# A change to a kernel

A Trainium2 kernel in raw Bass for eight cores. Each change is traced through the code before it is run; then its result is given, and at the end why.

## The inputs

From the reference program:

~~~python
kernel_name = 'mk_adaln_d1_jaxref_1024_f83685'
def setup_inputs(seed: int = 0):
    np.random.seed(seed)
    _w = jnp.asarray
    def _L0_attn_setup():
        import jax, jax.numpy as jnp
        import numpy as np
        B, S, D_IN = (4, 2048, 1024)
        D_Q = D_K = D_V = 1024
        key = jax.random.key(seed)
        ks = jax.random.split(key, 6)
        s = lambda d: 1.0 / np.sqrt(d)
        return {'x': jax.random.normal(ks[0], (B, S, D_IN), dtype=jnp.float32), 'Wk': jax.random.normal(ks[1], (D_K, D_IN), dtype=jnp.float32) * s(D_IN), 'Wq': jax.random.normal(ks[2], (D_Q, D_IN), dtype=jnp.float32) * s(D_IN), 'Wv': jax.random.normal(ks[3], (D_V, D_IN), dtype=jnp.float32) * s(D_IN), 'Wa': jax.random.normal(ks[4], (D_Q, D_K), dtype=jnp.float32) * s(D_K), 'Wb': jax.random.normal(ks[5], (D_V, D_V), dtype=jnp.float32) * s(D_V)}
    _L0_attn_in = _L0_attn_setup()
    def _L0_ffn_setup():
        import jax, jax.numpy as jnp
        import numpy as np
        BITS = 8
        LORA_RANK = 16
        LORA_ALPHA = 32
        SCALING = LORA_ALPHA / LORA_RANK
        def fake_quant_weight(w, bits=BITS):
            qmax = 2.0 ** (bits - 1) - 1
            scale = jnp.max(jnp.abs(w)) / qmax
            wq = jnp.clip(jnp.round(w / scale), -qmax - 1, qmax) * scale
            return w + jax.lax.stop_gradient(wq - w)
        def qat_lora_linear(x, W, b, A, B):
            Wq = fake_quant_weight(W)
            base = jnp.einsum('bsi,oi->bso', x, Wq) + b
            lora = jnp.einsum('bsr,or->bso', jnp.einsum('bsi,ri->bsr', x, A), B)
            return base + SCALING * lora
        key = jax.random.key(seed)
        ks = jax.random.split(key, 9)
        d, f = (1024, 4096)
        s_in = 1.0 / np.sqrt(d)
        s_ff = 1.0 / np.sqrt(f)
        return {'hidden_states': jax.random.normal(ks[0], (4, 2048, d), jnp.float32), 'W_fc': jax.random.normal(ks[1], (f, d), jnp.float32) * s_in, 'b_fc': jnp.zeros((f,), jnp.float32), 'A_fc': jax.random.normal(ks[2], (LORA_RANK, d), jnp.float32) * s_in, 'B_fc': jnp.zeros((f, LORA_RANK), jnp.float32), 'W_proj': jax.random.normal(ks[3], (d, f), jnp.float32) * s_ff, 'b_proj': jnp.zeros((d,), jnp.float32), 'A_proj': jax.random.normal(ks[4], (LORA_RANK, f), jnp.float32) * s_ff, 'B_proj': jnp.zeros((d, LORA_RANK), jnp.float32)}
    _L0_ffn_in = _L0_ffn_setup()
    _L0_c = _w((lambda *s: np.random.randn(*s).astype(np.float32) * 0.05)(4, 1024))
    _L0_wmod = _w((lambda *s: np.random.randn(*s).astype(np.float32) * 0.05)(1024, 6 * 1024) * (1024 ** -0.5))
    _d = {
        "L0_attn_x": _L0_attn_in["x"],
        "L0_attn_Wk": _L0_attn_in["Wk"],
        "L0_attn_Wq": _L0_attn_in["Wq"],
        "L0_attn_Wv": _L0_attn_in["Wv"],
        "L0_attn_Wa": _L0_attn_in["Wa"],
        "L0_attn_Wb": _L0_attn_in["Wb"],
        "L0_ffn_W_fc": _L0_ffn_in["W_fc"],
        "L0_ffn_b_fc": _L0_ffn_in["b_fc"],
        "L0_ffn_A_fc": _L0_ffn_in["A_fc"],
        "L0_ffn_B_fc": _L0_ffn_in["B_fc"],
        "L0_ffn_W_proj": _L0_ffn_in["W_proj"],
        "L0_ffn_b_proj": _L0_ffn_in["b_proj"],
        "L0_ffn_A_proj": _L0_ffn_in["A_proj"],
        "L0_ffn_B_proj": _L0_ffn_in["B_proj"],
        "L0_c": _L0_c,
        "L0_wmod": _L0_wmod,
    }
    _x0 = _d["L0_attn_x"]
    _d["L0_attn_x"] = jax.random.normal(jax.random.fold_in(jax.random.key(seed), 1), (4, 4096, 1024), dtype=_x0.dtype)
    del _x0
    return _d
~~~

## The kernel

This version passes the check below. Parts that the changes do not touch are left out, as marked.

~~~python
import numpy as np
import ml_dtypes
import concourse.bass as bass
import concourse.mybir as mybir
from concourse.bass_utils import run_bass_kernel_spmd
from concourse.alu_op_type import AluOpType as OP
from contextlib import ExitStack
F32 = mybir.dt.float32
BF16 = mybir.dt.bfloat16
AF = mybir.ActivationFunctionType
AX = mybir.AxisListType
S, OWN, D, FF, R = 4096, 2048, 1024, 4096, 16
NCH = 8
# ... lines 14 to 68 stand in the diff
    "outv", "outd0", "outd1",
)
def build():
    nc = bass.Bass("TRN2", target_bir_lowering=False, dynamic_dma_scratch_size=4096)
    def dram(name, shape, dt, kind):
        return nc.dram_tensor(name, shape, dt, kind=kind).ap()
    def din(name, shape, dt=F32):
        return dram(name, shape, dt, "ExternalInput")
    x_in = din("x_in", [S, D])
    ccol_in = din("ccol_in", [128, 8])
# ... lines 79 to 85 stand in the diff
    wpjT_in = din("wpjT_in", [FF, D])
    bfc_in = din("bfc_in", [128, 32])
# ... lines 88 to 91 left out
    x1_hbm = dram("x1_sc", [OWN, D], F32, "Internal")
    q_hbm = dram("q_sc", [NQT, 128, NCH, 128], BF16, "Internal")
# ... lines 94 to 96 left out
    am_hbm = dram("am_sc", [128, 2], F32, "Internal")
    es = ExitStack()
    def sb(name, cols, dt=F32):
        return es.enter_context(nc.sbuf_tensor(name, [128, cols], dt))
    KF = sb("KF", 32768, BF16)
    VT = sb("VT", 32768, BF16)
# ... lines 103 to 109 stand in the diff
    QS = sb("QS", 2048, BF16)
    idb = sb("idb", 128, BF16)
# ... lines 112 to 118 left out
    mv = sb("mv", 64)
    std1 = sb("std1", 32)
    rstd1 = sb("rstd1", 32)
# ... lines 122 to 127 left out
    amr = sb("amr", 2)
    amg = sb("amg", 2)
    inv = sb("inv", 2)
# ... lines 131 to 141 stand in the diff
    ga_bc = BC[:, 0:1024]
# ... lines 143 to 149 stand in the diff
    bpjB = MA[:, 1024:1536].bitcast(BF16)
    l1 = MA[:, 1536:1792].bitcast(BF16)
# ... lines 152 to 168 left out
    def bank(b):
        return PS[:, b * 512:(b + 1) * 512]
    def bankT(b):
        return PS[:, b * 512:(b + 1) * 512].bitcast(BF16)
    pE = PS[:, 0:2048]
    pO = PS[:, 2048:3072]
# ... lines 175 to 181 stand in the diff
        return wmod_in[kc * 128:(kc + 1) * 128, c0:c0 + 1024]
    def w_src(k):
# ... lines 184 to 187 left out
    def w_dst(k):
        if k < 32:
            ic, fq = k // 4, k % 4
            return wfq_hbm[ic * 128:(ic + 1) * 128, fq * 1024:(fq + 1) * 1024]
        return wpq_hbm[(k - 32) * 128:(k - 31) * 128, :]
    def src_of(kind, k):
# ... lines 194 to 196 left out
            return x_in[k * 128:(k + 1) * 128, :]
        if kind in ("am", "qz"):
# ... lines 199 to 208 stand in the diff
            e.dma_start(out=ccol[:], in_=ccol_in).then_inc(sm["ld0"], 16)
# ... lines 210 to 219 stand in the diff
            for s in range(4):
                e.wait_ge(sm["qs%d" % s], 16 * 8)
            e.dma_start(out=QS[:, 0:1024], in_=q_hbm[0]).then_inc(sm["ql0"], 16)
            for i in range(NQT):
                if i + 1 < NQT:
                    if i >= 1:
                        e.wait_ge(sm["sB"], i)
# ... lines 227 to 240 stand in the diff
            kf3 = KF[:].rearrange("p (i f) -> p i f", i=8)
            def wf_load(j):
# ... lines 243 to 251 left out
            e.wait_ge(sm["qz2"], 64)
# ... lines 253 to 259 left out
            e.dma_start(out=gbb_bc, in_=bpj_in.to_broadcast([128, D])).then_inc(sm["gbl"], 16)
            wf_load(2)
            fx_load(2)
            wf_load(3)
# ... lines 264 to 271 stand in the diff
            for j in range(4):
                e.dma_start(out=vt3[:, j * 8:(j + 1) * 8, :], in_=wp3[:, j * 8:(j + 1) * 8, :]
                            ).then_inc(sm["wp%d" % j], 16)
            for tb in range(4):
                for tt in range(4):
# ... lines 277 to 285 left out
                    if tb < 3:
                        if tt == 0:
                            e.wait_ge(sm["x1s%d" % (tb + 1)], 64)
                        fx_load(kt + 4)
        @blk.gpsimd
# ... lines 291 to 309 stand in the diff
                    if t >= 1:
                        e.wait_ge(sm["x1s%d" % ((t - 1) // 4)], 16 * ((t - 1) % 4 + 1))
# ... lines 312 to 328 stand in the diff
                        qk += 1
            e.wait_ge(sm["gbs"], 2)
# ... lines 331 to 346 left out
        def _(e):
            def mac(k):
# ... lines 349 to 363 left out
            def col_evict(seg):
                e.wait_ge(sm["mpe"], seg + 1)
                e.tensor_scalar(out=cols[SEG[seg]][:], in0=bank(BTB)[:, 0:8],
                                scalar1=1.0 if SEG[seg] in ("ca", "cb") else 0.0,
                                scalar2=None, op0=OP.add).then_inc(sm["mev"], 1)
            def gate_evict(seg, nself):
                e.wait_ge(sm["mpe"], seg + 1)
                e.tensor_copy(out=ga_bc, in_=pO).then_inc(sm["gmx"], 1)
                e.wait_ge(sm["gmx"], 3 * nself - 2)
                e.scalar_tensor_tensor(out=acc[seg % 2], in0=ga_bc, scalar=-1.0, in1=ga_bc,
                                       op0=OP.mult, op1=OP.max).then_inc(sm["gmx"], 1)
                e.tensor_scalar(out=ga_bc, in0=ga_bc, scalar1=0.0, scalar2=2.0, op0=OP.is_ge,
                                op1=OP.mult)
                e.wait_ge(sm["gmx"], 3 * nself - 1)
                e.tensor_scalar(out=acc[seg % 2], in0=acc[seg % 2], scalar1=0.25, scalar2=None, op0=OP.max
                                ).then_inc(sm["gmx"], 1)
                e.wait_ge(sm["gmx"], 3 * nself)
                e.scalar_tensor_tensor(out=ga_bc, in0=ga_bc, scalar=-1.0, in1=acc[seg % 2],
                                       op0=OP.add, op1=OP.mult).then_inc(sm["mev"], 1)
            def cast(kind, c, dst):
                n = PLACE[(kind, c)]
# ... lines 385 to 419 stand in the diff
                o = (k % 2) * 12
                e.bn_stats(out=bst[:, o:o + 6], in_=stg(n)[:, 0:512])
                e.bn_stats(out=bst[:, o + 6:o + 12], in_=stg(n)[:, 512:1024]
                           ).then_inc(sm["bns"], 1)
                e.wait_ge(sm["bns"], k + 1)
                e.bn_aggr(out=mv[:, 2 * k:2 * k + 2], in_=bst[:, o:o + 12]).then_inc(sm["lnv"], 1)
            def ln_apply(k):
# ... lines 427 to 442 stand in the diff
                    i_ = e.tensor_scalar(out=R3[:, (b % 2) * 4096 + ic * 512:
                                                (b % 2) * 4096 + (ic + 1) * 512],
                                         in0=kf(0, ic, b * 512, 512),
                                         scalar1=cols["ca"][:, ic:ic + 1],
# ... lines 447 to 461 stand in the diff
                e.tensor_reduce(out=amt[:, k:k + 1], in_=stg(n), axis=AX.X, op=OP.max,
                                apply_absolute_value=True).then_inc(sm["amx"], 1)
            def quant1(k):
                n = PLACE[("qz", k)]
                st_wait(e, n)
                e.tensor_scalar(out=stg(n), in0=stg(n), scalar1=inv[:, k // 32:k // 32 + 1],
                                scalar2=MAGIC, op0=OP.mult, op1=OP.add).then_inc(sm["qz1"], 1)
            def scales():
                e.wait_ge(sm["amx"], 64)
                for m in range(2):
                    e.tensor_reduce(out=amr[:, m:m + 1], in_=amt[:, m * 32:(m + 1) * 32],
                                    axis=AX.X, op=OP.max).then_inc(sm["amr"], 1)
# ... lines 474 to 495 left out
                        e.tensor_copy(out=dst, in_=stg(n)[:, 0:w]).then_inc(sm["lora"], 1)
# ... lines 497 to 519 left out
            def sums(t):
                c, m = (t % 2) * 8, (t % 2) * 8
                e.wait_ge(sm["expB"], t + 1)
                e.scalar_tensor_tensor(out=lcol[:, c + 2:c + 3], in0=lcol[:, c:c + 1],
                                       scalar=mcol[:, m + 4:m + 5], in1=lcol[:, c + 1:c + 2],
                                       op0=OP.mult, op1=OP.add).then_inc(sm["linv"], 1)
# ... lines 526 to 528 left out
            def evict_a(i, g):
# ... lines 530 to 536 stand in the diff
                    sums(i - 1)
                for _j in range(AMAX_A[i]):
                    amax(ak)
                    ak += 1
                for _j in range(QUANT_A[i]):
                    quant1(qk)
# ... lines 543 to 558 stand in the diff
                for _j in range(MACS[i]):
                    mac(mk)
# ... lines 561 to 567 left out
                e.wait_ge(sm["sB"], i + 1)
# ... lines 569 to 571 left out
                e.tensor_tensor(out=mcol[:, m + 1:m + 2], in0=mcol[:, m:m + 1],
                                in1=mcol[:, m + 2:m + 3], op=OP.min).then_inc(sm["nm"], 1)
                e.wait_ge(sm["nm"], 3 * i + 2)
                e.tensor_tensor(out=mcol[:, m + 3:m + 4], in0=mcol[:, m + 1:m + 2],
                                in1=mcol[:, m:m + 1], op=OP.subtract).then_inc(sm["nm"], 1)
# ... lines 577 to 582 stand in the diff
            head_rows(14)
            def ff_norm(kt):
# ... lines 585 to 587 left out
                e.tensor_scalar(out=QS[:, (kt % 2) * 1024:(kt % 2 + 1) * 1024],
                                in0=ST[:, (kt % 2) * 1024:(kt % 2 + 1) * 1024],
                                scalar1=mv2[:, 2 * kt:2 * kt + 1], scalar2=rstd2[:, kt:kt + 1],
                                op0=OP.subtract, op1=OP.mult).then_inc(sm["fxn"], 1)
            def ff_evict(kt):
# ... lines 593 to 596 left out
                for ic in range(8):
                    o = ic * 512 + tt * 128
                    i_ = e.tensor_scalar(out=h2(tb)[:, o:o + 128],
# ... lines 600 to 602 left out
                                         op0=OP.mult, op1=OP.add)
                i_.then_inc(sm["fh2"], 1)
# ... lines 605 to 610 stand in the diff
            ff_norm(0)
# ... lines 612 to 618 left out
            e.tensor_tensor(out=gbb_bc, in0=gbs_bc, in1=gbb_bc, op=OP.mult).then_inc(sm["gbs"], 1)
# ... lines 620 to 652 left out
        def _(e):
            e.wait_ge(sm["ld0"], 48)
            e.activation(out=scol[:], in_=ccol[:], func=AF.Silu).then_inc(sm["silu"], 1)
            def cast(kind, c, dst):
                n = PLACE[(kind, c)]
# ... lines 658 to 690 stand in the diff
            def queries(n):
                oc = n % 8
                e.wait_ge(sm["qmm"], n + 1)
                if n >= 4:
# ... lines 695 to 710 stand in the diff
                e.activation(out=alphaT[:, o:o + 1024], in_=bankT(BTA), func=AF.Copy
# ... lines 712 to 724 stand in the diff
                e.wait_ge(sm["pv"], i + 1)
# ... lines 726 to 728 left out
                e.activation(out=ah, in_=pO, func=AF.Copy, scale=lcol[:, c + 3:c + 4]
                             ).then_inc(sm["ahv"], 1)
            qk = 0
# ... lines 732 to 783 left out
        def _(e):
            def mm(out, lhsT, rhs, k, n):
                return e.matmul(out=out, lhsT=lhsT, rhs=rhs, start=(k == 0), stop=(k == n - 1))
# ... lines 787 to 790 left out
            for c in range(8):
                e.wait_ge(sm["wa"], c + 1)
                e.wait_ge(sm["wq"], c + 1)
                for g in range(8):
                    i_ = t2(g, c)
# ... lines 796 to 817 stand in the diff
                    i_ = e.matmul(out=bank(BTB)[:, ic:ic + 1],
                                  lhsT=acc[seg % 2][:, ic * 128:(ic + 1) * 128],
                                  rhs=ones[:, 0:1], start=True, stop=True)
                i_.then_inc(sm["mpe"], 1)
            def mod_gate(seg):
                e.wait_ge(sm["mac"], 8 * (seg + 1))
                for h in range(2):
                    i_ = e.matmul(out=bank(BO + h), lhsT=ones[:],
# ... lines 826 to 871 stand in the diff
                    e.wait_ge(sm["hown"], b + 1)
                if n >= 4:
                    e.wait_ge(sm["qev"], n - 3)
                for ic in range(8):
                    i_ = mm(bank(n % 4), m_sb[:, ic * 1024 + oc * 128:ic * 1024 + (oc + 1) * 128],
# ... lines 877 to 890 stand in the diff
                    for jb in range(4):
                        i_ = mm(bank(jb), QS[:, p * 1024 + oc * 128:p * 1024 + (oc + 1) * 128],
                                kf(half, oc, jb * 512, 512), oc, 8)
                if part == 3:
                    i_.then_inc(sm["sB" if half else "sA"], 1)
            def flip(alpha, g, sem):
# ... lines 897 to 900 left out
                i_.then_inc(sm[sem], 1)
            def values(i, j0, j1):
                for jc in range(j0, j1):
                    for vc in range(2):
                        i_ = mm(bank(BO + vc), alphaT[:, jc * 128:(jc + 1) * 128],
                                VT[:, jc * 1024 + vc * 512:jc * 1024 + (vc + 1) * 512], jc, 32)
                if j1 == 32:
                    i_.then_inc(sm["pv"], 1)
# ... lines 909 to 921 left out
            e.wait_ge(sm["qev"], 32)
            e.wait_ge(sm["kfe"], 16)
            for i in range(NQT):
# ... lines 925 to 955 stand in the diff
                e.wait_ge(sm["expA"], i + 1)
                if i == 0:
                    e.wait_ge(sm["kfe"], 32)
                for part in range(4):
                    scores(i, 1, part)
# ... lines 961 to 969 stand in the diff
            def ff_tokens(kt):
# ... lines 971 to 1063 left out
def kernel(L0_attn_x, L0_attn_Wk, L0_attn_Wq, L0_attn_Wv, L0_attn_Wa, L0_attn_Wb,
           L0_ffn_W_fc, L0_ffn_b_fc, L0_ffn_A_fc, L0_ffn_B_fc, L0_ffn_W_proj,
           L0_ffn_b_proj, L0_ffn_A_proj, L0_ffn_B_proj, L0_c, L0_wmod):
    def f32(a):
        return np.ascontiguousarray(np.asarray(a, dtype=np.float32))
# ... lines 1069 to 1072 left out
    lora = np.zeros((4, 128, 1024), np.float32)
    for j in range(4):
        for ic in range(8):
# ... lines 1076 to 1083 left out
    lora[3, 0:R, :] = b_pjB.T
    common = {
# ... lines 1086 to 1092 stand in the diff
        "wpjT_in": f32(np.asarray(L0_ffn_W_proj).T),
        "bfc_in": f32(np.asarray(L0_ffn_b_fc).reshape(32, 128).T),
# ... lines 1095 to 1114 left out
~~~

## The check

Each version is built for the chip and then run in the instruction-level simulator with its race detector on. The run must end, and the outputs must be finite and agree with the reference within bounds. A version can fail by a data race, a semaphore race, a deadlock, NaN or inf, wrong values, a read of memory that it has not written, or a refusal by the build. The simulator fills memory that was never written with NaN and refuses most reads of bytes that still belong to an earlier tile.

## Change 1, to the kernel above

~~~diff
--- before.py
+++ after.py
@@ -14,55 +14,84 @@
 NQT = 16
 NKT = 32
 MAGIC = 12582912.0
+SEG = ("sa", "ca", "ga", "sb", "cb", "gb")
+SEG_COL = {"sa": 0, "ca": 1, "ga": 2, "sb": 3, "cb": 4, "gb": 5}
+MACS = [8, 0, 8, 8, 8] + [0] * 11
+AMAX_A = [0, 0, 3, 3, 3, 4, 4, 4, 4] + [0] * 7
+AMAX_B = [0, 0, 2, 2, 2, 9, 8, 8, 8] + [0] * 7
+QUANT_A = [0] * 10 + [2, 2, 2, 2, 2, 2]
+QUANT_B = [0] * 9 + [6, 8, 8, 8, 8, 8, 6]
+I_FIN = 9
+NQO = 6
 LOADS = []
 FREED = []
-def _stage(kind, k, sem):
+SLOT = []
+def _stage(kind, k, sem, count, slot):
     LOADS.append((kind, k))
-    FREED.append((sem, k + 1))
+    FREED.append((sem, count))
+    SLOT.append(slot)
+def _wm(k, ring):
+    _stage("wm", k, "mac", k + 1, len(LOADS) % ring)
+def _x(k):
+    _stage("x", k, "xnp" if k % 2 else "xn", k // 2 + 1, len(LOADS) % 8)
 for _c in range(8):
-    _stage("wa", _c, "wa")
-    _stage("wq", _c, "wq")
+    _stage("wa", _c, "wa", _c + 1, len(LOADS) % 8)
+    _stage("wq", _c, "wq", _c + 1, len(LOADS) % 8)
 for _c in range(8):
-    _stage("wk", _c, "wk")
+    _stage("wk", _c, "wk", _c + 1, len(LOADS) % 8)
+    if _c % 2 == 1:
+        _x(_c // 2)
+for _k in range(16):
+    _wm(_k, 8)
+    if _k % 4 == 3:
+        _x(4 + _k // 4)
+for _k in range(8, 32):
+    _x(_k)
+N_X = len(LOADS)
 for _k in range(8):
-    _stage("wm", _k, "mac")
+    _wm(16 + _k, 4)
 for _c in range(8):
-    _stage("wv", _c, "wv")
-    _stage("wb", _c, "wb")
-for _k in range(8, 24):
-    _stage("wm", _k, "mac")
-for _k in range(32):
-    _stage("x", _k, "xn")
+    _stage("wb", _c, "wb", _c + 1, len(LOADS) % 4)
+for _c in range(8):
+    _stage("wv", _c, "wv", _c + 1, len(LOADS) % 4)
 N_START = len(LOADS)
-for _k in range(24, 48):
-    _stage("wm", _k, "mac")
-for _k in range(64):
-    _stage("am", _k, "amx")
-for _k in range(4):
-    _stage("lo", _k, "lora")
-for _k in range(64):
-    _stage("qz", _k, "qz2")
+RING = (0, 1, 2, 3, 8, 9)
+_n = {"wm": 24, "am": 0, "qz": 0}
+def _fill(kind, count):
+    for _ in range(count):
+        k = _n[kind]
+        sem = {"wm": "mac", "am": "amx", "qz": "qz2"}[kind]
+        _stage(kind, k, sem, k + 1, RING[(len(LOADS) - N_START) % 6])
+        _n[kind] = k + 1
+N_IT = []
+for _i in range(NQT):
+    _fill("am", AMAX_A[_i])
+    _fill("qz", QUANT_A[_i])
+    if _i == I_FIN:
+        for _k in range(4):
+            _stage("lo", _k, "lora", _k + 1, RING[(len(LOADS) - N_START) % 6])
+    if _i >= 2:
+        _fill("wm", MACS[_i])
+    _fill("am", AMAX_B[_i])
+    _fill("qz", QUANT_B[_i])
+    N_IT.append(len(LOADS))
 PLACE = {what: n for n, what in enumerate(LOADS)}
-NST = 4
-SEG = ("ga", "sa", "ca", "sb", "cb", "gb")
-SEG_COL = {"sa": 0, "ca": 1, "ga": 2, "sb": 3, "cb": 4, "gb": 5}
-MACS = [8, 8, 8] + [0] * 13
-AMAX_A = [0, 0, 0, 3, 3, 3, 3, 3, 3] + [0] * 7
-AMAX_B = [0, 0, 0, 9, 9, 9, 9, 10] + [0] * 8
-QUANT_A = [0] * 9 + [1, 1, 1, 1, 0, 0, 0]
-QUANT_B = [0] * 8 + [4, 8, 8, 8, 8, 8, 8, 8]
-I_MOD = 3
-I_FIN = 8
+BEFORE, USES = [], []
+for _m in range(len(LOADS)):
+    _same = [j for j in range(_m) if SLOT[j] == SLOT[_m]]
+    BEFORE.append(_same[-1] if _same else None)
+    USES.append(len(_same) + 1)
 SEMS = (
-    "ld0", "kset", "silu", "st0", "st1", "st2", "st3",
+    "ld0", "kset", "silu", "st0", "st1", "st2", "st3", "st4", "st5", "st6", "st7", "st8", "st9",
     "wa", "wq", "wk", "wv", "wb", "mac", "mpe", "mev", "gbst",
-    "t2mm", "t2d", "t2a", "mmm", "md", "ma", "vmm", "vev",
-    "bns", "lnv", "lstd", "rstd", "xn", "xtr", "kfe", "hown", "qmm", "qev",
+    "t2mm", "t2a", "mmm", "ma", "vmm", "vev",
+    "bns", "lnv", "lstd", "rstd", "xn", "xnp", "xtr", "kfe", "hown", "qmm", "qev",
     "qs0", "qs1", "qs2", "qs3", "ql0", "ql1",
     "sA", "sB", "mA", "nm", "expA", "expB", "corr", "resc", "linv",
     "trA", "trB", "tAe", "tBe", "pv", "ahv", "aht", "ahe", "op", "x1v", "ln2",
     "xr", "x1s0", "x1s1", "x1s2", "x1s3",
-    "gmx", "amx", "amr", "amst", "amg", "fin", "lora", "qz1", "qz2", "qf0", "qf1", "qp0", "qp1",
+    "gmx", "amx", "amr", "amst", "amg", "fin", "lora", "qz1", "qz2",
+    "qf0", "qf1", "qf2", "qf3", "qf4", "qf5", "qp0", "qp1", "qp2", "qp3", "qp4", "qp5",
     "std2", "rs2", "wf0", "wf1", "wf2", "wf3", "wf4", "wf5", "wf6", "wf7",
     "wp0", "wp1", "wp2", "wp3", "gbl", "gbs", "fx0", "fx1", "fxn", "ftr", "fh2",
     "l1mm", "l1e", "fc", "gelu", "l2mm", "l2e", "pj", "pjm", "rl0", "rl1", "radd",
@@ -79,7 +108,7 @@
     wmod_in = din("wmod_in", [D, 6 * D])
     wk_in = din("wk_in", [D, D])
     wq_in = din("wq_in", [D, D])
-    wv_in = din("wv_in", [D, D])
+    wv_in = din("wv_in", [8, 128, 1024])
     wa_in = din("wa_in", [D, D])
     wbT_in = din("wbT_in", [D, D])
     wfcT_in = din("wfcT_in", [D, FF])
@@ -103,7 +132,7 @@
     R2 = sb("R2", 8192, BF16)
     R1 = sb("R1", 8192, BF16)
     R3 = sb("R3", 8192, BF16)
-    ST = sb("ST", NST * 1024)
+    ST = sb("ST", 4096)
     XR = sb("XR", 1024)
     MA = sb("MA", 2048)
     BC = sb("BC", 2304)
@@ -131,11 +160,15 @@
     inv2 = sb("inv2", 2)
     qsc = sb("qsc", 2)
     def stg(n):
-        s = n % NST
-        return ST[:, s * 1024:(s + 1) * 1024]
+        t = SLOT[n]
+        if t < 4:
+            return ST[:, t * 1024:(t + 1) * 1024]
+        if t < 8:
+            return R1[:, (t - 4) * 2048:(t - 3) * 2048].bitcast(F32)
+        return R3[:, (t - 8) * 2048:(t - 7) * 2048].bitcast(F32)
     wa_sb, wq_sb = VT[:, 16384:24576], VT[:, 24576:32768]
     wk_sb, t2_sb = KF[:, 16384:24576], KF[:, 24576:32768]
-    wb_sb, wv_sb = VT[:, 0:8192], R3[:]
+    wb_sb, wv_sb = R3[:], R1[:]
     m_sb, wvb = R2[:], R1[:]
     alphaA, alphaB, alphaT = R2[:, 0:2048], R2[:, 2048:4096], R2[:, 4096:8192]
     acc = [MA[:, 0:1024], MA[:, 1024:2048]]
@@ -143,7 +176,8 @@
     amb = BC[:, 0:256]
     ah = BC[:, 1024:1536].bitcast(BF16)
     ahT = BC[:, 1536:2048].bitcast(BF16)
-    qout = [MA[:, 0:512].bitcast(BF16), MA[:, 512:1024].bitcast(BF16)]
+    qout = [MA[:, 0:512].bitcast(BF16), MA[:, 512:1024].bitcast(BF16)] + [
+        R3[:, 4096 + j * 1024:4096 + (j + 1) * 1024] for j in range(4)]
     afc = BC[:, 0:512].bitcast(BF16)
     bfcB = BC[:, 512:1024].bitcast(BF16)
     apj = BC[:, 2048:2304].bitcast(BF16)
@@ -175,7 +209,7 @@
     BO, BTA, BTB = 4, 6, 7
     sm = {n: es.enter_context(nc.semaphore("s_" + n)) for n in SEMS}
     def st_wait(e, n):
-        e.wait_ge(sm["st%d" % (n % NST)], 16 * (n // NST + 1))
+        e.wait_ge(sm["st%d" % SLOT[n]], 16 * USES[n])
     def seg_src(k):
         seg, kc = SEG[k // 8], k % 8
         c0 = SEG_COL[seg] * 1024
@@ -199,10 +233,18 @@
             return w_src(k)
         if kind == "lo":
             return lora_in[k]
-        w = {"wa": wa_in, "wq": wq_in, "wk": wk_in, "wv": wv_in, "wb": wbT_in}[kind]
+        if kind == "wv":
+            return wv_in[k]
+        w = {"wa": wa_in, "wq": wq_in, "wk": wk_in, "wb": wbT_in}[kind]
         return w[k * 128:(k + 1) * 128, :]
     def qstore_sem(k):
-        return "q%s%d" % ("f" if k < 32 else "p", k % 2)
+        return "q%s%d" % ("f" if k < 32 else "p", k % NQO)
+    def qstore_count(k):
+        return sum(1 for j in range(0 if k < 32 else 32, k + 1) if j % NQO == k % NQO)
+    def all_stored(e, ks):
+        for j in range(NQO):
+            e.wait_ge(sm[qstore_sem(max(k for k in ks if k % NQO == j))],
+                      16 * qstore_count(max(k for k in ks if k % NQO == j)))
     with nc.Block() as blk:
         @blk.sync
         def _(e):
@@ -210,10 +252,12 @@
             e.dma_start(out=idb[:], in_=idb_in).then_inc(sm["ld0"], 16)
             e.dma_start(out=bfc[:], in_=bfc_in).then_inc(sm["ld0"], 16)
             def load(n):
-                if n >= NST:
-                    e.wait_ge(sm[FREED[n - NST][0]], FREED[n - NST][1])
+                if BEFORE[n] is not None:
+                    e.wait_ge(sm[FREED[BEFORE[n]][0]], FREED[BEFORE[n]][1])
+                if SLOT[n] >= 8 and BEFORE[n] is None:
+                    e.wait_ge(sm["vmm"], 16)
                 e.dma_start(out=stg(n), in_=src_of(*LOADS[n])
-                            ).then_inc(sm["st%d" % (n % NST)], 16)
+                            ).then_inc(sm["st%d" % SLOT[n]], 16)
             for n in range(N_START):
                 load(n)
             n = N_START
@@ -227,14 +271,10 @@
                     p = (i + 1) % 2
                     e.dma_start(out=QS[:, p * 1024:(p + 1) * 1024], in_=q_hbm[i + 1]
                                 ).then_inc(sm["ql%d" % p], 16)
-                k = MACS[i] + AMAX_A[i] + AMAX_B[i] + QUANT_A[i] + QUANT_B[i]
-                if i == I_FIN:
-                    k += 4
-                for _j in range(k):
+                while n < N_IT[i]:
                     load(n)
                     n += 1
-            e.wait_ge(sm["qf0"], 16 * 16)
-            e.wait_ge(sm["qf1"], 16 * 16)
+            all_stored(e, range(32))
             e.wait_ge(sm["sB"], NQT)
             e.wait_ge(sm["hown"], 4)
             wf3 = wfq_hbm.rearrange("(i p) f -> p i f", p=128)
@@ -264,8 +304,7 @@
             fx_load(3)
             for j in range(4, 8):
                 wf_load(j)
-            e.wait_ge(sm["qp0"], 16 * 16)
-            e.wait_ge(sm["qp1"], 16 * 16)
+            all_stored(e, range(32, 64))
             e.wait_ge(sm["pv"], NQT)
             wp3 = wpq_hbm.rearrange("(h p) o -> p h o", p=128)
             vt3 = VT[:].rearrange("p (h o) -> p h o", h=32)
@@ -291,19 +330,45 @@
         def _(e):
             e.memset(ones[:], 1.0)
             e.memset(epsc[:], 1e-5).then_inc(sm["kset"], 1)
+            def ln_apply(k):
+                n = PLACE[("x", k)]
+                st_wait(e, n)
+                e.wait_ge(sm["rstd"], k + 1)
+                if k == 17:
+                    e.wait_ge(sm["t2mm"], 16)
+                e.tensor_scalar(out=VT[:, k * 1024:(k + 1) * 1024], in0=stg(n),
+                                scalar1=mv[:, 2 * k:2 * k + 1], scalar2=rstd1[:, k:k + 1],
+                                op0=OP.subtract, op1=OP.mult).then_inc(sm["xnp"], 1)
+            for k in range(1, 11, 2):
+                ln_apply(k)
             for n in range(32):
+                if n % 4 == 0 and 11 + n // 2 < 27:
+                    ln_apply(11 + n // 2)
                 b, oc, s = n // 8, n % 8, n % 4
                 e.wait_ge(sm["qev"], n + 1)
                 e.dma_start(out=q_hbm[b * 4:(b + 1) * 4, :, oc, :].rearrange("a p q -> p a q"),
                             in_=QS[:, s * 512:(s + 1) * 512].rearrange("p (a q) -> p a q", a=4)
                             ).then_inc(sm["qs%d" % s], 16)
+            for k in range(27, 32, 2):
+                ln_apply(k)
+            def cast(kind, c, dst):
+                n = PLACE[(kind, c)]
+                st_wait(e, n)
+                e.tensor_copy(out=dst[:, c * 1024:(c + 1) * 1024], in_=stg(n)
+                              ).then_inc(sm[kind], 1)
+            e.wait_ge(sm["qmm"], 32)
+            for c in range(8):
+                cast("wb", c, wb_sb)
+            e.wait_ge(sm["xn"], 16)
+            for c in range(8):
+                cast("wv", c, wv_sb)
             def quant_store(k):
                 e.wait_ge(sm["qz2"], k + 1)
-                e.dma_start(out=w_dst(k), in_=qout[k % 2]).then_inc(sm[qstore_sem(k)], 16)
+                e.dma_start(out=w_dst(k), in_=qout[k % NQO]).then_inc(sm[qstore_sem(k)], 16)
             qk = 0
             for i in range(NQT + 2):
                 t = i - 2
-                if i == I_MOD:
+                if i == 5:
                     e.wait_ge(sm["mev"], 6)
                     e.dma_start(out=gb_hbm, in_=ga_bc[0:1, :]).then_inc(sm["gbst"], 16)
                 if t >= 0:
@@ -312,17 +377,17 @@
                         e.wait_ge(sm["ln2"], t)
                     e.dma_start(out=XR[:], in_=x_in[t * 128:(t + 1) * 128, :]
                                 ).then_inc(sm["xr"], 16)
-                    e.wait_ge(sm["x1v"], 2 * (t + 1))
-                    e.dma_start(out=x1_hbm[t * 128:(t + 1) * 128, :], in_=XR[:]
-                                ).then_inc(sm["x1s%d" % (t // 4)], 16)
                 if i == I_FIN:
                     e.wait_ge(sm["amr"], 2)
-                    e.dma_start(out=am_hbm, in_=amr[:]
-                                ).then_inc(sm["amst"], 16)
+                    e.dma_start(out=am_hbm, in_=amr[:]).then_inc(sm["amst"], 16)
                     e.wait_ge(sm["amst"], 16)
                     e.wait_ge(sm["gbst"], 16)
                     e.dma_start(out=amb, in_=am_hbm.rearrange("p m -> (p m)")[None, :]
                                 .to_broadcast([128, 256])).then_inc(sm["amg"], 16)
+                if t >= 0:
+                    e.wait_ge(sm["x1v"], 2 * (t + 1))
+                    e.dma_start(out=x1_hbm[t * 128:(t + 1) * 128, :], in_=XR[:]
+                                ).then_inc(sm["x1s%d" % (t // 4)], 16)
                 if i < NQT:
                     for _j in range(QUANT_A[i] + QUANT_B[i]):
                         quant_store(qk)
@@ -385,35 +450,6 @@
                 st_wait(e, n)
                 e.tensor_copy(out=dst[:, c * 1024:(c + 1) * 1024], in_=stg(n)
                               ).then_inc(sm[kind], 1)
-            for c in range(8):
-                cast("wq", c, wq_sb)
-            for g in range(0, 16, 2):
-                e.wait_ge(sm["t2mm"], g + 1)
-                o = (g // 2) * 1024
-                e.tensor_copy(out=t2_sb[:, o:o + 512], in_=bank(g % 8)).then_inc(sm["t2d"], 1)
-                if g == 6:
-                    for k in range(0, 8):
-                        mac(k)
-            gate_done = False
-            for g in range(0, 16, 2):
-                e.wait_ge(sm["mmm"], g + 1)
-                o = (g // 2) * 1024
-                e.tensor_copy(out=m_sb[:, o:o + 512], in_=bank(g % 8)).then_inc(sm["md"], 1)
-            for c in range(8):
-                cast("wb", c, wb_sb)
-            gate_evict(0, 1)
-            for g in range(16):
-                e.wait_ge(sm["vmm"], g + 1)
-                if g == 0:
-                    e.wait_ge(sm["mev"], 1)
-                o = (g // 2) * 1024 + (g % 2) * 512
-                e.tensor_tensor(out=wvb[:, o:o + 512], in0=bank(g % 8),
-                                in1=ga_bc[:, (g % 2) * 512:(g % 2 + 1) * 512], op=OP.mult
-                                ).then_inc(sm["vev"], 1)
-            for k in range(8, 24):
-                mac(k)
-                if k % 8 == 7:
-                    col_evict(k // 8)
             def ln_stats(k):
                 n = PLACE[("x", k)]
                 st_wait(e, n)
@@ -427,16 +463,17 @@
                 n = PLACE[("x", k)]
                 e.wait_ge(sm["lstd"], k + 1)
                 e.reciprocal(out=rstd1[:, k:k + 1], in_=std1[:, k:k + 1]).then_inc(sm["rstd"], 1)
-                e.wait_ge(sm["rstd"], k + 1)
-                if k == 0:
-                    e.wait_ge(sm["vmm"], 16)
-                e.tensor_scalar(out=VT[:, k * 1024:(k + 1) * 1024], in0=stg(n),
-                                scalar1=mv[:, 2 * k:2 * k + 1], scalar2=rstd1[:, k:k + 1],
-                                op0=OP.subtract, op1=OP.mult).then_inc(sm["xn"], 1)
+                if k % 2 == 0:
+                    e.wait_ge(sm["rstd"], k + 1)
+                    if k == 16:
+                        e.wait_ge(sm["t2mm"], 16)
+                    e.tensor_scalar(out=VT[:, k * 1024:(k + 1) * 1024], in0=stg(n),
+                                    scalar1=mv[:, 2 * k:2 * k + 1], scalar2=rstd1[:, k:k + 1],
+                                    op0=OP.subtract, op1=OP.mult).then_inc(sm["xn"], 1)
             def own_block(b):
                 e.wait_ge(sm["kfe"], 4 * (b + 1))
                 if b == 0:
-                    e.wait_ge(sm["mev"], 3)
+                    e.wait_ge(sm["mev"], 2)
                 if b >= 2:
                     e.wait_ge(sm["qmm"], 8 * (b - 1))
                 for ic in range(8):
@@ -447,15 +484,30 @@
                                          scalar2=cols["sa"][:, ic:ic + 1],
                                          op0=OP.mult, op1=OP.add)
                 i_.then_inc(sm["hown"], 1)
-            ln_stats(0)
-            for k in range(32):
-                if k + 1 < 32:
-                    ln_stats(k + 1)
-                ln_apply(k)
-                if k < 17 and k % 4 == 1 and k > 1:
-                    own_block(k // 4 - 1)
-                if k == 17:
-                    own_block(3)
+            for c in range(8):
+                cast("wq", c, wq_sb)
+            for c in range(8):
+                cast("wk", c, wk_sb)
+                if c % 2 == 1:
+                    k = c // 2
+                    ln_stats(k)
+                    if k >= 1:
+                        ln_apply(k - 1)
+            for j in range(16):
+                mac(j)
+                if j % 4 == 3:
+                    k = 4 + j // 4
+                    ln_stats(k)
+                    ln_apply(k - 1)
+            col_evict(0)
+            col_evict(1)
+            own_block(0)
+            for k in range(8, 32):
+                ln_stats(k)
+                ln_apply(k - 1)
+                if k in (11, 15, 20):
+                    own_block({11: 1, 15: 2, 20: 3}[k])
+            ln_apply(31)
             def amax(k):
                 n = PLACE[("am", k)]
                 st_wait(e, n)
@@ -530,7 +582,7 @@
                 e.wait_ge(sm["trA"], 2 * i + g + 1)
                 e.tensor_copy(out=alphaT[:, g * 1024:(g + 1) * 1024], in_=bankT(BTA)
                               ).then_inc(sm["tAe"], 1)
-            mk, ak, qk = 24, 0, 0
+            mk, ak, qk = 16, 0, 0
             for i in range(NQT):
                 m = (i % 2) * 8
                 if i >= 1:
@@ -543,16 +595,17 @@
                     qk += 1
                 if i == I_FIN:
                     scales()
-                if i == I_MOD - 1:
-                    col_evict(3)
-                if i == I_MOD:
-                    col_evict(4)
+                if i == 3 or i == 4:
+                    col_evict(i)
+                if i == 5:
                     gate_evict(5, 2)
                 if i >= 2:
                     head_rows(i - 2)
                 e.wait_ge(sm["sA"], i + 1)
                 e.tensor_reduce(out=mcol[:, m:m + 1], in_=pE, axis=AX.X, op=OP.max, negate=True
                                 ).then_inc(sm["mA"], 1)
+                if i == 1:
+                    gate_evict(2, 1)
                 if i == I_FIN:
                     scales2()
                     lora_ops()
@@ -577,6 +630,16 @@
                 e.wait_ge(sm["corr"], i + 1)
                 e.tensor_scalar(out=alphaA, in0=alphaA, scalar1=mcol[:, m + 4:m + 5],
                                 scalar2=None, op0=OP.mult).then_inc(sm["resc"], 1)
+                if i == 1:
+                    for g in range(16):
+                        e.wait_ge(sm["vmm"], (g // 2) * 2 + 2)
+                        if g == 0:
+                            e.wait_ge(sm["mev"], 3)
+                        o = g * 512
+                        e.tensor_tensor(out=wvb[:, o:o + 512],
+                                        in0=bank((6, 7, 4, 5)[g % 4]),
+                                        in1=ga_bc[:, (g % 2) * 512:(g % 2 + 1) * 512], op=OP.mult
+                                        ).then_inc(sm["vev"], 1)
                 evict_a(i, 0)
                 evict_a(i, 1)
             sums(15)
@@ -605,6 +668,8 @@
             def ff_l1(tb):
                 e.wait_ge(sm["l1mm"], tb + 1)
                 e.tensor_copy(out=l1, in_=bank(BTA)).then_inc(sm["l1e"], 1)
+            e.wait_ge(sm["qz2"], 64)
+            all_stored(e, range(32, 64))
             e.wait_ge(sm["std2"], 1)
             e.reciprocal(out=rstd2[:, 0:14], in_=std2[:, 0:14]).then_inc(sm["rs2"], 1)
             e.wait_ge(sm["rs2"], 1)
@@ -658,33 +723,14 @@
                 st_wait(e, n)
                 e.activation(out=dst[:, c * 1024:(c + 1) * 1024], in_=stg(n), func=AF.Copy
                              ).then_inc(sm[kind], 1)
-            for c in range(8):
-                cast("wa", c, wa_sb)
-            for c in range(4):
-                cast("wk", c, wk_sb)
-            for g in range(1, 16, 2):
-                e.wait_ge(sm["t2mm"], g + 1)
-                o = (g // 2) * 1024 + 512
-                e.activation(out=t2_sb[:, o:o + 512], in_=bank(g % 8), func=AF.Copy
-                             ).then_inc(sm["t2a"], 1)
-                if g == 7:
-                    for c in range(4, 8):
-                        cast("wk", c, wk_sb)
-            for c in range(0, 2):
-                cast("wv", c, wv_sb)
-            for g in range(1, 16, 2):
-                e.wait_ge(sm["mmm"], g + 1)
-                o = (g // 2) * 1024 + 512
-                e.activation(out=m_sb[:, o:o + 512], in_=bank(g % 8), func=AF.Copy
-                             ).then_inc(sm["ma"], 1)
-            for c in range(2, 8):
-                cast("wv", c, wv_sb)
             def std_dev(k):
                 e.wait_ge(sm["lnv"], k + 1)
                 e.activation(out=std1[:, k:k + 1], in_=mv[:, 2 * k + 1:2 * k + 2], func=AF.Sqrt,
                              bias=epsc[:, 0:1]).then_inc(sm["lstd"], 1)
             def keys(k):
                 e.wait_ge(sm["xtr"], k + 1)
+                if k == 16:
+                    e.wait_ge(sm["mmm"], 16)
                 e.activation(out=kf_tile(k),
                              in_=bankT(BTA + k % 2).rearrange("p (i t) -> p i t", i=8),
                              func=AF.Copy).then_inc(sm["kfe"], 1)
@@ -695,16 +741,37 @@
                     e.wait_ge(sm["qs%d" % (n % 4)], 16 * (n // 4))
                 e.activation(out=QS[:, (n % 4) * 512:(n % 4 + 1) * 512], in_=bank(n % 4),
                              func=AF.Copy, scale=cols["ca"][:, oc:oc + 1]).then_inc(sm["qev"], 1)
+            def fold1(g):
+                e.wait_ge(sm["t2mm"], g + 1)
+                e.activation(out=t2_sb[:, g * 512:(g + 1) * 512], in_=bank(g % 8), func=AF.Copy
+                             ).then_inc(sm["t2a"], 1)
+            def fold2(g):
+                e.wait_ge(sm["mmm"], g + 1)
+                e.activation(out=m_sb[:, g * 512:(g + 1) * 512], in_=bank(g % 6), func=AF.Copy
+                             ).then_inc(sm["ma"], 1)
+            for c in range(8):
+                cast("wa", c, wa_sb)
+            for g in range(16):
+                fold1(g)
             e.wait_ge(sm["kset"], 1)
             std_dev(0)
             std_dev(1)
-            for k in range(32):
+            for g in range(16):
+                fold2(g)
+                if g == 1:
+                    std_dev(2)
+                    std_dev(3)
+                if g >= 8 and g % 2 == 0:
+                    keys((g - 8) // 2)
+                if g == 9 or g == 13:
+                    std_dev(4 + (g - 9) // 4)
+            for k in range(4, 32):
                 if k + 2 < 32:
                     std_dev(k + 2)
                 keys(k)
-                if k >= 4 and k < 20:
-                    queries(2 * (k - 4))
-                    queries(2 * (k - 4) + 1)
+                if k >= 8 and k < 24:
+                    queries(2 * (k - 8))
+                    queries(2 * (k - 8) + 1)
             def evict_b(i, g):
                 e.wait_ge(sm["trB"], 2 * i + g + 1)
                 o = 2048 + g * 1024
@@ -712,13 +779,11 @@
                              ).then_inc(sm["tBe"], 1)
             def quant2(k):
                 e.wait_ge(sm["qz1"], k + 1)
-                if k >= 2:
-                    kk = k - 2
-                    base = 0 if kk < 32 else 32
-                    e.wait_ge(sm[qstore_sem(kk)], 16 * ((kk - base) // 2 + 1))
+                if k >= NQO:
+                    e.wait_ge(sm[qstore_sem(k - NQO)], 16 * qstore_count(k - NQO))
                 if k == 0:
                     e.wait_ge(sm["mev"], 6)
-                e.activation(out=qout[k % 2], in_=stg(PLACE[("qz", k)]), func=AF.Copy,
+                e.activation(out=qout[k % NQO], in_=stg(PLACE[("qz", k)]), func=AF.Copy,
                              bias=-MAGIC).then_inc(sm["qz2"], 1)
             def heads(i):
                 c = (i % 2) * 8
@@ -796,22 +861,34 @@
                     if c == 7:
                         i_.then_inc(sm["t2mm"], 1)
             for g in range(8, 16):
-                e.wait_ge(sm["t2d" if g % 2 == 0 else "t2a"], (g - 8) // 2 + 1)
+                e.wait_ge(sm["t2a"], g - 7)
                 for c in range(8):
                     i_ = t2(g, c)
                 i_.then_inc(sm["t2mm"], 1)
+            def tokens(k):
+                e.wait_ge(sm["xnp" if k % 2 else "xn"], k // 2 + 1)
+                if k == 0:
+                    e.wait_ge(sm["ld0"], 48)
+                if k >= 2:
+                    e.wait_ge(sm["kfe"], k - 1)
+                for ic in range(8):
+                    i_ = e.transpose(out=bankT(BTA + k % 2)[:, ic * 128:(ic + 1) * 128],
+                                     in_=VT[:, k * 1024 + ic * 128:k * 1024 + (ic + 1) * 128],
+                                     identity=idb[:])
+                i_.then_inc(sm["xtr"], 1)
             e.wait_ge(sm["wk"], 8)
-            e.wait_ge(sm["t2d"], 8)
-            e.wait_ge(sm["t2a"], 8)
+            e.wait_ge(sm["t2a"], 16)
             for g in range(16):
                 ic, h = g // 2, g % 2
-                if g >= 8:
-                    e.wait_ge(sm["md" if g % 2 == 0 else "ma"], (g - 8) // 2 + 1)
+                if g >= 6:
+                    e.wait_ge(sm["ma"], g - 5)
                 for kc in range(8):
-                    i_ = mm(bank(g % 8),
+                    i_ = mm(bank(g % 6),
                             t2_sb[:, kc * 1024 + ic * 128:kc * 1024 + (ic + 1) * 128],
                             wk_sb[:, kc * 1024 + h * 512:kc * 1024 + (h + 1) * 512], kc, 8)
                 i_.then_inc(sm["mmm"], 1)
+                if g >= 7 and g % 2 == 1 and g < 15:
+                    tokens((g - 7) // 2)
             def mod_cols(seg):
                 e.wait_ge(sm["mac"], 8 * (seg + 1))
                 for ic in range(8):
@@ -826,46 +903,14 @@
                                   rhs=acc[seg % 2][:, h * 512:(h + 1) * 512],
                                   start=True, stop=True)
                 i_.then_inc(sm["mpe"], 1)
-            e.wait_ge(sm["md"], 8)
-            e.wait_ge(sm["ma"], 8)
-            e.wait_ge(sm["kset"], 1)
-            mod_gate(0)
-            def vfold(g, c):
-                ic, h = g // 2, g % 2
-                return mm(bank(g % 8), wv_sb[:, c * 1024 + ic * 128:c * 1024 + (ic + 1) * 128],
-                          wb_sb[:, c * 1024 + h * 512:c * 1024 + (h + 1) * 512], c, 8)
-            for c in range(8):
-                e.wait_ge(sm["wv"], c + 1)
-                e.wait_ge(sm["wb"], c + 1)
-                for g in (0, 1, 2, 3, 6, 7, 4, 5):
-                    if c == 0 and g == 4:
-                        e.wait_ge(sm["mev"], 1)
-                    i_ = vfold(g, c)
-                    if c == 7 and g in (0, 1, 2, 3):
-                        i_.then_inc(sm["vmm"], 1)
-                    if c == 7 and g == 5:
-                        i_.then_inc(sm["vmm"], 4)
-            for g in range(8, 16):
-                e.wait_ge(sm["vev"], g - 7)
-                for c in range(8):
-                    i_ = vfold(g, c)
-                i_.then_inc(sm["vmm"], 1)
-            e.wait_ge(sm["vev"], 16)
-            mod_cols(1)
-            e.wait_ge(sm["mev"], 2)
-            mod_cols(2)
-            def tokens(k):
-                e.wait_ge(sm["xn"], k + 1)
-                if k == 0:
-                    e.wait_ge(sm["ld0"], 48)
-                    e.wait_ge(sm["mev"], 3)
-                if k >= 2:
-                    e.wait_ge(sm["kfe"], k - 1)
-                for ic in range(8):
-                    i_ = e.transpose(out=bankT(BTA + k % 2)[:, ic * 128:(ic + 1) * 128],
-                                     in_=VT[:, k * 1024 + ic * 128:k * 1024 + (ic + 1) * 128],
-                                     identity=idb[:])
-                i_.then_inc(sm["xtr"], 1)
+            def vfold(ic):
+                for h in range(2):
+                    b_ = (6, 7, 4, 5)[(2 * ic + h) % 4]
+                    for c in range(8):
+                        i_ = mm(bank(b_),
+                                wv_sb[:, ic * 1024 + c * 128:ic * 1024 + (c + 1) * 128],
+                                wb_sb[:, c * 1024 + h * 512:c * 1024 + (h + 1) * 512], c, 8)
+                    i_.then_inc(sm["vmm"], 1)
             def query_mm(n):
                 b, oc = n // 8, n % 8
                 if oc == 0:
@@ -877,14 +922,19 @@
                             R3[:, (b % 2) * 4096 + ic * 512:(b % 2) * 4096 + (ic + 1) * 512],
                             ic, 8)
                 i_.then_inc(sm["qmm"], 1)
-            for k in range(6):
+            for k in range(4, 8):
                 tokens(k)
+            e.wait_ge(sm["ma"], 16)
+            e.wait_ge(sm["kset"], 1)
+            e.wait_ge(sm["kfe"], 8)
+            mod_cols(0)
+            e.wait_ge(sm["mev"], 1)
+            mod_cols(1)
+            e.wait_ge(sm["mev"], 2)
             for n in range(32):
                 query_mm(n)
                 if n % 2 == 1:
-                    tokens(6 + n // 2)
-            for k in range(22, 32):
-                tokens(k)
+                    tokens(8 + n // 2)
             def scores(i, half, part):
                 p = i % 2
                 for oc in (2 * part, 2 * part + 1):
@@ -925,31 +975,49 @@
                 e.wait_ge(sm["ql%d" % (i % 2)], 16 * (i // 2 + 1))
                 if i >= 1:
                     e.wait_ge(sm["expB"], i)
-                if i == I_MOD - 1:
+                if i == 3:
                     mod_cols(3)
-                if i == I_MOD:
+                if i == 4:
+                    e.wait_ge(sm["mev"], 4)
                     mod_cols(4)
+                if i == 5:
                     e.wait_ge(sm["ahv"], i - 1)
                     mod_gate(5)
                 scores(i, 0, 0)
+                if i == 0:
+                    tokens(24)
+                    tokens(25)
                 if i >= 1:
                     e.wait_ge(sm["tAe"], 2 * i)
                     flip(alphaB, 0, "trB")
                 scores(i, 0, 1)
+                if i == 0:
+                    tokens(26)
+                    tokens(27)
                 if i >= 2:
-                    if i == I_MOD - 1:
-                        e.wait_ge(sm["mev"], 4)
-                    if i == I_MOD:
-                        e.wait_ge(sm["mev"], 6)
+                    if i >= 3 and i <= 5:
+                        e.wait_ge(sm["mev"], i + 1)
                     heads_t(i - 2)
                 if i >= 1:
                     e.wait_ge(sm["tBe"], 2 * i - 1)
                     flip(alphaB, 1, "trB")
                 scores(i, 0, 2)
+                if i == 0:
+                    tokens(28)
+                    tokens(29)
+                if i == 1:
+                    mod_gate(2)
                 if i >= 2:
+                    if i == 2:
+                        e.wait_ge(sm["vev"], 16)
                     out_proj(i - 2)
                 scores(i, 0, 3)
+                if i == 0:
+                    tokens(30)
+                    tokens(31)
                 if i >= 1:
+                    if i == 1:
+                        e.wait_ge(sm["gmx"], 1)
                     if i >= 2:
                         e.wait_ge(sm["x1v"], 2 * (i - 1))
                     values(i - 1, 0, 16)
@@ -961,9 +1029,20 @@
                 if i >= 1:
                     e.wait_ge(sm["tBe"], 2 * i)
                     values(i - 1, 16, 28)
+                if i == 1:
+                    values(0, 28, 32)
+                    e.wait_ge(sm["wb"], 8)
+                    for ic in range(8):
+                        e.wait_ge(sm["wv"], ic + 1)
+                        if ic == 1:
+                            e.wait_ge(sm["ahv"], 1)
+                        if ic >= 2:
+                            e.wait_ge(sm["vev"], 2 * ic - 2)
+                        vfold(ic)
+                    e.wait_ge(sm["vev"], 14)
                 e.wait_ge(sm["resc"], i + 1)
                 flip(alphaA, 0, "trA")
-                if i >= 1:
+                if i >= 2:
                     values(i - 1, 28, 32)
                 e.wait_ge(sm["tAe"], 2 * i + 1)
                 flip(alphaA, 1, "trA")
@@ -1086,7 +1165,8 @@
         "wmod_in": f32(L0_wmod),
         "wk_in": f32(L0_attn_Wk),
         "wq_in": f32(L0_attn_Wq),
-        "wv_in": f32(L0_attn_Wv),
+        "wv_in": f32(np.asarray(L0_attn_Wv).reshape(8, 128, 8, 128).transpose(2, 1, 0, 3)
+                     .reshape(8, 128, 1024)),
         "wa_in": f32(L0_attn_Wa),
         "wbT_in": f32(np.asarray(L0_attn_Wb).T),
         "wfcT_in": f32(np.asarray(L0_ffn_W_fc).T),
~~~

### Trace

1. The hunks, in order.
- Tables: `SEG` reordered; `_stage` takes a slot and count; slots 0–9; `mk` now starts at 16; new semaphores `xnp`, `st4`–`st9`, `qf2`–`qf5`, `qp2`–`qp5`.
- `wv_in` becomes [8,128,1024]; `ST` is 4096 columns.
- `stg` maps slots 4–7 onto R1 and 8–9 onto R3; `wb_sb` is R3, `wv_sb` is R1 (as is `wvb`); `qout` has six buffers.
- Sync: `load` waits through `BEFORE`/`FREED`; QS and quant loads run to `N_IT[i]`; `all_stored` replaces pair waits.
- GpSimd: odd `ln_apply`, `wb`/`wv` casts, reordered `amb` and XR traffic.
- Vector: casts, statistics, MACs, `col_evict`, `own_block` reordered; gate 2 and the `wvb` product move into iteration 1.
- Scalar: all folds, `keys`, `std_dev` reordered.
- PE: `tokens` interleaved with fold 2, `mod_cols` moved, `vfold` moved to i = 1.
- Host: `wv_in` permuted.

2. Does the permuted `wv_in` feed `vfold` correctly? The host gives `wv_in[ic][p][c*128+q] = Wv[c*128+p, ic*128+q]`. `vfold` takes `wv_sb[:, ic*1024 + c*128:...]`, the block the old code read at `c*1024 + ic*128`. The values agree.

3. Is the in-place `wvb` over `wv_sb` safe? The product for g writes `wvb[:, g*512:...]`, inside chunk ic = g//2, after `vmm >= (g//2)*2 + 2`. At g = 0 that is 2, both halves of `vfold(0)`; at g = 15 it is 16. Chunk ic is read only by `vfold(ic)`, so the wait closes it. Banks 6, 7, 4, 5 repeat every two ic, and `vev >= 2*ic - 2` holds each reuse until its products are read; ic = 1 waits `ahv >= 1` before banks 4 and 5.

4. Do staging slots 4–7 collide with R1's other users? x loads there are read by Vector (`bn_stats`, even `ln_apply`) and GpSimd (odd). The `wv` casts sit after GpSimd's last odd `ln_apply` and after `xn >= 16`. Slots 8–9 wait `vmm >= 16` on first use, and `qout[2..5]` sit at R3[4096:8192], clear of those slots at R3[0:4096].

5. The start-up order on the early banks: fold 1 uses `bank(g % 8)` with `t2a >= g-7`; fold 2 uses `bank(g % 6)` with `ma >= g-5`, starting after `t2a >= 16`. `tokens` uses banks 6 and 7, outside g % 6. No overlap there. `tokens(0)`–`tokens(3)` follow g = 7, 9, 11, 13, and scalar `keys(0)`–`keys(3)` follow fold 2 at g = 8, 10, 12, 14.

6. Statistics run by hand on Vector. In the wk loop c = 1, 3, 5, 7: `ln_stats(0)`; `ln_stats(1)`, `ln_apply(0)`; `ln_stats(2)`, `ln_apply(1)`; `ln_stats(3)`, `ln_apply(2)`. In the MAC loop, j = 3: `ln_stats(4)`, `ln_apply(3)`; j = 7: stats 5, apply 4; j = 11: stats 6, apply 5; j = 15: stats 7, apply 6. Then come `col_evict(0)`, `col_evict(1)`, `own_block(0)`, and only then `for k in range(8, 32): ln_stats(k); ln_apply(k - 1)`, whose first apply is 7. Vector's `ln_apply(k)` holds the only printed `reciprocal` incrementing `rstd` for tile k, so `rstd` stands at 7 when Vector reaches `col_evict(0)`.

7. What lets `col_evict(0)` go? It opens with `e.wait_ge(sm["mpe"], seg + 1)`, hence `mpe >= 1`. The first `mpe` increment is `mod_cols(0)` on PE. PE runs `for k in range(4, 8): tokens(k)`, then waits `ma >= 16`, `kset`, `kfe >= 8`, and then `mod_cols(0)`.

8. Can PE pass `tokens(7)`? It waits `sm["xnp"]` for 7//2 + 1 = 4. The fourth `xnp` increment is GpSimd's `ln_apply(7)` (k = 1, 3, 5, 7). That does `e.wait_ge(sm["rstd"], k + 1)`, i.e. `rstd >= 8`. The eighth `rstd` increment is Vector's `ln_apply(7)`, which stands behind `col_evict(0)` in Vector's program. The cycle is Vector `mpe >= 1` → PE `xnp >= 4` → GpSimd `rstd >= 8` → Vector. The Trainium skill describes the Vector queue as strict FIFO and says matmuls start and complete in program order, so neither engine can step past its blocked instruction. `kfe >= 8` would also demand `keys(7)`, which needs the same `xtr`. No other printed line increments `rstd`, `mpe` or `xnp`.

9. Is there a second such place? `N_X` is 16 + 8 + 4 + 16 + 4 + 24 = 72, so wm 16 is load 72, slot 0, and wm 20 is load 76, slot 0 again. Its `BEFORE` is load 72, freed at `mac >= 17`. These loads all lie in `for n in range(N_START): load(n)`, ahead of the QS load that increments `ql0`. `mac(16)` is issued in Vector's loop at i = 0 after `e.wait_ge(sm["sA"], i + 1)`; PE's `sA` follows `scores(0, 0, *)`, behind `ql0 >= 16`. Sync therefore waits on Vector, Vector on PE, PE on sync: a second cycle, reached only if the first were absent.

10. Later places, briefly. `col_evict(3)`, `col_evict(4)` and `gate_evict(5, 2)` match `mev` 4, 5, 6 and `gmx` 4, 5, 6. `qstore_count` matches `k % 6` within each half, per half name. None is reached.

11. Weighing: the accesses checked before the stall are separated by waits, so no race is visible ahead of it. The Vector–PE–GpSimd cycle at token tile 7 depends on no timing and is met on every schedule, before any query is formed. The sync cycle over wm 20 stands behind it. The forecast is a deadlock in the start-up phase.

Verdict before the run: it deadlocks (chance of passing: 2 in 100).

### Result

The version deadlocked.

~~~text
DeadlockException: Deadlock detected!
simulate(): machine quiescent with 5 timeline(s) still parked — deadlock:
  Core 0: DVE waits for PE, PE waits for PL, PL waits for DVE.
  Core 0: DVE is stuck at I-1251 (EventSemaphore, just before kernel.py:431): s_mpe (Sem119) is 0 and must be >= 1. PE I-4324 (Matmult, kernel.py:895) would add 1, but comes 21 instructions after I-4303, where PE is stuck; 5 more instructions would add to it.
  Core 0: PE is stuck at I-4303 (EventSemaphore, just before kernel.py:875): s_xnp (Sem133) is 3 and must be >= 4. PL I-691 (TensorScalarPtr, kernel.py:339) would add 1, but comes 1 instruction after I-690, where PL is stuck; 12 more instructions would add to it.
  Core 0: PL is stuck at I-690 (EventSemaphore, just before kernel.py:339): s_rstd (Sem131) is 7 and must be >= 8. DVE I-1271 (Reciprocal, kernel.py:465) would add 1, but comes 20 instructions after I-1251, where DVE is stuck; 24 more instructions would add to it.
  Core 0: ACT is stuck at I-3043 (EventSemaphore, just before kernel.py:728): s_lnv (Sem129) is 8 and must be >= 9. DVE I-1269 (BNStatsAggregate, kernel.py:461) would add 1, but comes 18 instructions after I-1251, where DVE is stuck; 23 more instructions would add to it.
  Core 0: SP is stuck at I-151 (EventSemaphore, just before kernel.py:259): s_xnp (Sem133) is 3 and must be >= 4. PL I-691 (TensorScalarPtr, kernel.py:339) would add 1, but comes 1 instruction after I-690, where PL is stuck; 12 more instructions would add to it.
~~~

## Trying a fix

Step 8 found this: `s_mpe` 0, `s_xnp` 3, `s_rstd` 7. ACT's `s_lnv` 8 shows tiles 8 and 9 must precede `col_evict(0)` too, since `keys(6)` and `keys(7)` follow `std_dev(8)` and `std_dev(9)`. Step 9's load cycle is mended by stopping start-up at `N_X`.

~~~diff
--- before.py
+++ after.py
@@ -259,7 +259,7 @@
                 e.dma_start(out=stg(n), in_=src_of(*LOADS[n])
                             ).then_inc(sm["st%d" % SLOT[n]], 16)
-            for n in range(N_START):
+            for n in range(N_X):
                 load(n)
-            n = N_START
+            n = N_X
             for s in range(4):
                 e.wait_ge(sm["qs%d" % s], 16 * 8)
@@ -500,10 +500,11 @@
                     ln_stats(k)
                     ln_apply(k - 1)
-            col_evict(0)
-            col_evict(1)
-            own_block(0)
             for k in range(8, 32):
                 ln_stats(k)
                 ln_apply(k - 1)
+                if k == 9:
+                    col_evict(0)
+                    col_evict(1)
+                    own_block(0)
                 if k in (11, 15, 20):
                     own_block({11: 1, 15: 2, 20: 3}[k])
~~~

`rstd` reaches 9 and `lnv` 10 before Vector waits for `mpe`, so `tokens(7)` and `kfe >= 8` can complete. `N_IT[0]` equals `N_START`, so the remaining start-up loads follow both first query loads, while Vector's iteration 0 frees their slots. The main risk is hidden Scalar order around `heads(0)`, which must release `ahv` during iteration 1, and around the quantising steps with six buffers. Those parts are likely sound. Chance of passing: 80 in 100.

The patched version passed the check.

The pass confirms that the patched order finishes in the simulator; it was not run on a chip. It cures the fault, but no hunk was tested alone. It gives up issuing the loads of wm 16 to 23, `wb` and `wv` ahead of the query loads; by step 9 none from wm 20 on could have been issued there. Vector's iteration 0 frees only the slots that wm 16 to 23 held; those that `wb` and `wv` held are freed by GpSimd's casts, so the try's phrase "frees their slots" was too wide. `s_lnv` at 8 shows only `std_dev(8)` blocked; tile 9 follows from `std_dev(k + 2)` at k = 7. The forecast guessed at left-out Scalar lines ("likely sound").

## Why change 1 failed

The rule comes from the code: each engine runs its program in order, and a wait cannot be met by an increment that needs the wait to be passed first.

Change 1 put `col_evict(0)` on Vector ahead of `ln_apply(7)`, and put `mod_cols(0)`, which it waits for, on PE behind `tokens(7)`, which needs that `ln_apply(7)` through GpSimd.

Before the change, Vector's `col_evict(1)` and `col_evict(2)` at start-up also stood ahead of the first `ln_stats`, but PE ran `mod_cols(1)` and `mod_cols(2)` ahead of `tokens(0)`, so these two evictions needed no tile work. `col_evict(3)` and `col_evict(4)` came in the query loop, after all the tile work. Sync issued the loads for wm 24 onwards after the first QS load.

A chip would hang too: these are real semaphore waits, and the hang page of the Trainium skill names unsatisfiable waits as a cause.

The trace in hindsight. Steps 6 to 8 decided it. Step 8 has one false sentence: "No other printed line increments `rstd`, `mpe` or `xnp`." `mod_gate` also ends in `i_.then_inc(sm["mpe"], 1)`; it comes later on PE, so the cycle stands. Step 8 also stopped at `xtr` for `kfe >= 8` and missed ACT's `std_dev(8)` and `std_dev(9)`, so moving `ln_apply(7)` alone would, by the code, have left a cycle (not run).

Step 9's second cycle recounts: load 72 is wm 16, load 76 is wm 20, both slot 0, freed at `mac >= 17`. The failing run never reached it. The patched version lacks it, loading `N_X` = 72 items (0 to 71) before the QS loads, and since its hunks ran together, the pass does not show this cycle by itself.

The failing run left steps 2, 3 and 10 untested, and of step 4 the `wv` casts, slots 8 and 9 and the extra `qout` buffers; the patched version ran through them and passed. Step 1 is wrong in one detail: only the staged loads run to `N_IT[i]`, while the QS loads are issued outside that loop.

To carry over. When a per-tile loop is split over engines and a cross-engine wait is placed between two of its trips, count each semaphore at that wait and check that the increments its partners need come earlier on the same engine. Repeat the count for every engine that works tiles ahead, as `std_dev(k + 2)` does.
